# A change to a kernel

A Trainium2 kernel in raw Bass. Each change is traced through the code before it is run; then its result is given, and at the end why.

## The inputs

From the reference program:

~~~python
kernel_name = 'mk_decoder_preln_d1_seqx_r4_e7ee21'
~~~

The reference program's inputs, by name, type and shape:

~~~text
x: float32 [4, 1024, 256]
ctx_1024: float32 [4, 77, 256]
mask_BxSxS2_ik0: int32 [4, 1024, 77]
L0_attn_qkv_w: float32 [768, 256]
L0_attn_qkv_b: float32 [768]
L0_attn_out_w: float32 [256, 256]
L0_attn_out_b: float32 [256]
L0_xattn_Wq: float32 [256, 256]
L0_xattn_bq: float32 [256]
L0_xattn_Wk: float32 [256, 256]
L0_xattn_bk: float32 [256]
L0_xattn_Wv: float32 [256, 256]
L0_xattn_bv: float32 [256]
L0_xattn_Wo: float32 [256, 256]
L0_xattn_bo: float32 [256]
L0_ffn_index_b: int32 [512]
L0_ffn_index_t: int32 [512]
L0_ffn_sw1: float32 [128, 256]
L0_ffn_sb1: float32 [128]
L0_ffn_sw2: float32 [128, 256]
L0_ffn_sb2: float32 [128]
L0_ffn_sw3: float32 [256, 128]
L0_ffn_sb3: float32 [256]
L0_ffn_s_ln_g: float32 [128]
L0_ffn_s_ln_b: float32 [128]
L0_ffn_sg_w: float32 [1, 256]
L0_ffn_sg_b: float32 [1]
L0_ffn_eg_w: float32 [8, 256]
L0_ffn_eg_b: float32 [8]
L0_ffn_exp_bias: float32 [8]
L0_ffn_ew1: float32 [8, 128, 256]
L0_ffn_eb1: float32 [8, 128]
L0_ffn_ew2: float32 [8, 128, 256]
L0_ffn_eb2: float32 [8, 128]
L0_ffn_ew3: float32 [8, 256, 128]
L0_ffn_eb3: float32 [8, 256]
L0_ffn_sel_ln_g: float32 [128]
L0_ffn_sel_ln_b: float32 [128]
~~~

## The kernel

This version passes the check below. Parts that the changes do not touch are left out, as marked.

~~~python
from collections import namedtuple
from contextlib import ExitStack
import concourse.bass as bass
from concourse import mybir
F32 = mybir.dt.float32
BF16 = mybir.dt.bfloat16
I32 = mybir.dt.int32
U32 = mybir.dt.uint32
ALU = mybir.AluOpType
ACT = mybir.ActivationFunctionType
P = 128
NB, S, D = 4, 1024, 256
TPB = S // P
NT = NB * TPB
CH = D // P
NH, HD = 16, 16
HC = NH // CH
HV = HD + 1
# ... lines 19 to 23 left out
EPS = 1e-6
# ... lines 25 to 28 left out
GT = 4
NG = NT // GT
GW = GT * P
AHEAD = 8
# ... lines 33 to 36 left out
UNITS = (tuple(("F", g) for g in range(5)) + (("G", 0),) + tuple(("F", g) for g in range(5, NG - 1))
         + tuple(("M", k) for k in range(NMG)) + (("F", NG - 1),))
# ... lines 39 to 41 left out
FIRST_M = AT[("M", 0)]
BIAS_ROWS = 64 + NE
def wait(eng, sem, value):
    if value > 0:
        eng.wait_ge(sem, value)
def decoder_block(nc, A):
    ctx = ExitStack()
    with ctx:
        def sb(name, shape, dt=F32):
            return ctx.enter_context(nc.sbuf_tensor(name, shape, dt))
        def sem(name):
            return ctx.enter_context(nc.semaphore(name))
        ident = sb("ident", [P, P])
# ... lines 55 to 61 stand in the diff
        mean128 = sb("mean128", [P, P])
        zero1 = sb("zero1", [P, 1])
        w_qkv = sb("w_qkv", [P, CH, 3 * D])
# ... lines 65 to 115 left out
        h1 = sb("h1", [P, 2, D])
        h1t = sb("h1t", [P, 3, CH, GW])
        arena = sb("arena", [P, 3, 4 * CH * GW])
# ... lines 119 to 127 stand in the diff
        h2 = sb("h2", [P, 2, D])
        h2t = sb("h2t", [P, 2, CH, P])
        sc = sb("sc", [P, 2, KX])
# ... lines 131 to 140 left out
        def qpar(slot, ch, par):
# ... lines 142 to 148 left out
        def qkc(slot, ch):
            k = 2 * CH + CH * slot + ch
            return arena[:, 2, k * GW:(k + 1) * GW]
# ... lines 152 to 156 left out
        in_h = h1t[:, :, :, :].rearrange("p s c n -> p (s c n)")
# ... lines 158 to 223 left out
        sbank = [ctx.enter_context(nc.psum_tensor(f"sbank{i}", [P, 512], F32)) for i in range(RG)]
        bank = [ctx.enter_context(nc.psum_tensor(f"bank{i}", [P, 512], F32)) for i in range(4)]
        ident_in, consts_in, ones_set = sem("ident_in"), sem("consts_in"), sem("ones_set")
        w_qkv_in, b_qkv_in, w_attn_in, w_x_in, w_ffn_in, w_moe_in = (
            sem(f"{n}_in") for n in ("w_qkv", "b_qkv", "w_attn", "w_x", "w_ffn", "w_moe"))
        x_first = [sem(f"x_first{h}") for h in range(2)]
        x_in = [None] + [sem(f"x_in{g}") for g in range(1, NG)]
        mask_in = [sem(f"mask_in{g}") for g in range(2)]
# ... lines 232 to 243 stand in the diff
         init_dve, first_stat, mv_first_ready, u_ready, z_ready, zstat_done, zmv_ready, out_ready) = (
            sem(f"dve_{n}") for n in ("x1", "x2", "stat", "mv", "s_masked", "qk", "qkc", "ksum", "state",
                                      "v", "max", "nmx", "attn", "den", "rden", "rsum", "xmask", "prep",
                                      "init", "first_stat", "mv_first", "u", "z", "zstat", "zmv", "out"))
        (init_pool, s_pooled, ve_ready, rr_ready, nr_ready, h2_ready, x_biased, xbias_ready,
         first_chain, zve_ready, zr_ready, x2_biased) = (
            sem(f"pool_{n}") for n in ("init", "s", "ve", "rr", "nr", "h2", "x_biased", "xbias",
                                       "first", "zve", "zr", "x2_biased"))
        logit_pe, rank_pe, oht_pe, mxa_done, mztr_done, gbe_done = (
            sem(f"pe_g_{n}") for n in ("logit", "rank", "oht", "mxa", "mztr", "gbe"))
        elog_done, oht_ready, mth_ready, mzt_ready, pair_exp, hg_scaled = (
            sem(f"act_g_{n}") for n in ("elog", "oht", "mth", "mzt", "pair", "hg"))
        (idx_ready, cols_ready, g_stat, g_agg, logit_ready, gate_chain, onehot_ready, pair_ready,
         rank_read, slot_ready, block_ready, mu_ready, mz_ready, mstat_done, mzmv_ready, mzn_ready, ys_ready, gsh_ready,
         ga_ready, gb_ready, gout_ready) = (
            sem(f"dve_g_{n}") for n in ("idx", "cols", "stat", "agg", "logit", "gate", "onehot", "pair",
                                        "rank_read", "slot", "block", "mu", "mz", "mstat", "mzmv", "mzn", "ys", "gsh",
                                        "ga", "gb", "out"))
        h3_pooled, g_ve, g_nr, hg_ready, mve_ready, mr_ready = (
            sem(f"pool_g_{n}") for n in ("h3", "ve", "nr", "hg", "mve", "mr"))
        zeroed, placed = sem("zeroed"), sem("placed")
        hs_loaded = [sem(f"hs_loaded{k}") for k in range(NMG)]
        ys_stored = sem("ys_stored")
        gathered = sem("gathered")
        gathered_ys = [sem(f"gathered_ys{m}") for m in range(MT)]
        scattered = sem("scattered")
# ... lines 270 to 272 left out
        rows = A["rows"].rearrange("n (a d) -> (n a) d", a=2)[0:NT * P, :]
        rows_v = rows.rearrange("(t p) d -> t p d", p=P)
        rows_2 = A["rows"].rearrange("n (a d) -> (n a) d", a=2)
# ... lines 276 to 280 left out
        def tok(t):
            return slice((t % GT) * P, (t % GT + 1) * P)
        def starts(t):
            return t % TPB == 0
        def is_tile(t):
            return 0 <= t < NT
# ... lines 287 to 305 left out
        def _(sp):
# ... lines 307 to 331 left out
            sp.wait_ge(x1_ready, 1)
# ... lines 333 to 354 left out
            for n, (what, k) in enumerate(UNITS):
# ... lines 356 to 362 left out
                if what == "M":
                    store_ys(k)
            sp.wait_ge(out_stored, 16 * NG)
            sp.wait_ge(scattered, 16 * MT)
        @block.tensor
        def _(pe):
            def transpose(dst, src):
                return pe.transpose(dst, src, ident[:, :])
            def tr_h1(t, dst):
                wait(pe, h1_ready, t + 1)
                for ch in range(CH):
                    mm = transpose(dst[:, ch * P:(ch + 1) * P], h1[:, t % 2, ch * P:(ch + 1) * P])
                mm.then_inc(t1_done, 1)
            def qk_block(g, blk, dst):
                wait(pe, h1t_ready, GT * (g + 1))
                cb = BLOCKS[blk]
                for ch in range(CH):
                    mm = pe.matmul(dst[:, :], w_qkv[:, ch, cb * P:(cb + 1) * P], h1t[:, g % 3, ch, :],
                                   start=(ch == 0), stop=(ch == CH - 1))
                mm.then_inc(qk_done, 1)
            def values(t):
                wait(pe, h1t_ready, t + 1)
                for ch in range(CH):
                    mm = pe.matmul(bank[0][:, 0:D], h1t[:, (t // GT) % 3, ch, tok(t)], w_qkv[:, ch, 2 * D:3 * D],
                                   start=(ch == 0), stop=(ch == CH - 1))
                mm.then_inc(v_done, 1)
            def scores(t):
                slot = (t // GT) % 2
                wait(pe, qk_ready, 4 * (t // GT) + 2)
                wait(pe, qpar_ready, 4 * (t // GT + 1))
                wait(pe, s_masked, 2 * t)
                wait(pe, s_copied, 2 * t)
                for ch in range(CH):
                    for r in range(RG):
                        rows = slice(32 * r, 32 * r + 32)
                        both = sbank[r][:, 2 * ch * P:2 * (ch + 1) * P].rearrange("p (s n) -> p s n", s=2)
# ... lines 399 to 404 stand in the diff
                wait(pe, x2_ready, t - 2)
                wait(pe, state_ready, 2 * updates(t - 1) + 2)
                for ch in range(CH):
                    for r in range(RG):
                        rows = slice(32 * r, 32 * r + 32)
                        pe.matmul(bank[3][rows, ch * P:(ch + 1) * P],
                                  state[rows, (t - 1) % 3, ch, :, :].rearrange("p s e -> p (s e)"),
                                  qall(slot, ch)[rows, tok(t)], start=(ch == 0), stop=False, skip_group_check=True)
            def numerators(t):
                wait(pe, h1t_ready, min(t + 1 + AHEAD + 1, NT))
# ... lines 415 to 419 left out
                for ch in range(CH):
                    for par in range(2):
                        for r in range(RG):
                            head = HC * ch + 2 * r + par
                            v_of = vp[:, t % 3, head // 2, 32 * par:32 * par + 32]
                            mm = pe.matmul(bank[3][32 * r:32 * r + 32, ch * P:(ch + 1) * P], v_of,
                                           s_t[:, r, 2 * ch + par, :], start=(first and ch + par == 0),
                                           stop=(ch + par == 2), skip_group_check=True)
                mm.then_inc(num_done, 1)
            def step(pe, i):
                K, M, B, F, V = i, i - 1, i - 3, i + AHEAD, i + 1
                g = i // GT + 1
                if is_tile(B):
                    wait(pe, h2_ready, B + 1)
                    wait(pe, pt_ready, B)
# ... lines 435 to 446 stand in the diff
                        wait(pe, h2t_ready, B + 1)
# ... lines 448 to 469 stand in the diff
                    wait(pe, h2t_ready, B + 1)
                    off = (B // TPB) * KX
                    for ch in range(CH):
# ... lines 473 to 478 stand in the diff
                    from_state(M)
                if is_tile(M):
                    numerators(M)
                if is_tile(K) and (K + 1) % TPB:
                    wait(pe, ktok_ready, K + 1)
                    wait(pe, x2_ready, i - 3)
                    wait(pe, h1t_ready, min(i + AHEAD + 1, NT))
                    wait(pe, v_ready, K + 1)
                    for ch in range(CH):
                        for r in range(RG):
                            col = D + ch * 2 * HD
                            v_of = vp[:, K % 3, RG * ch + r, :].rearrange("p (s e) -> p s e", s=2)[:, :, 0:HD]
                            mm = pe.matmul(bank[3][32 * r:32 * r + 32, col:col + 2 * HD],
                                           k_tok[:, K % 2, ch * P + 32 * r:ch * P + 32 * r + 32], v_of,
# ... lines 493 to 508 stand in the diff
                if i >= NT:
                    to_features(pe, i - NT)
                if is_tile(M):
                    wait(pe, attn_ready, M + 1)
                    if is_tile(V):
                        wait(pe, v_ready, V + 1)
                    for ch in range(CH):
                        mm = pe.matmul(bank[0][:, 0:D], attn_t[:, M % 2, ch, :], w_out[:, ch, :],
                                       start=(ch == 0), stop=(ch == CH - 1))
                    mm.then_inc(out_done, 1)
                if is_tile(B):
                    wait(pe, pt_ready, B + 1)
                    if is_tile(M):
                        wait(pe, attn_ready, M + 1)
                    if is_tile(K):
                        wait(pe, state_ready, 2 * updates(K + 1))
                    pe.matmul(bank[3][:, 0:D], prob_t[:, B % 2, :], w_value[0:KX, B // TPB, :], start=True, stop=True)\
                        .then_inc(px_done, 1)
                if i >= NT:
                    y_products(pe, i - NT - 2)
            def prep(pe):
                pe.wait_ge(w_x_in, 16 * 7)
                pe.wait_ge(qk_ready, 4)
                for n, (w, out) in enumerate(((w_xk, 0), (w_xv, 2))):
                    for fo in range(CH):
# ... lines 534 to 536 left out
                        mm.then_inc(prep_pe, 1)
                    if n == 0:
                        for t in range(AHEAD - 2, AHEAD):
                            wait(pe, h1t_ready, t - 1)
                            tr_h1(t, bank[2 + t % 2])
                for eo in range(CH):
                    pe.wait_ge(prep_act, 2)
# ... lines 544 to 546 left out
                    mm.then_inc(prep_pe, 1)
                pe.wait_ge(prep_act, 4)
                pe.wait_ge(prep_dve, 1)
                for fc in range(CH):
# ... lines 551 to 556 stand in the diff
                    for i in range(2):
                        bt = 2 * pr + i
                        for fc in range(CH):
                            mm = pe.matmul(sbank[3 - 3 * pr][0:KX, i * D:(i + 1) * D], xv_t[:, fc, bt * KX:(bt + 1) * KX],
                                           w_xo[:, fc, :], start=(fc == 0), stop=(fc == CH - 1))
                    mm.then_inc(prep_pe, 1)
                pe.wait_ge(prep_act, 6)
                pe.wait_ge(prep_dve, 3)
                pe.matmul(sbank[1][:, 0:D], lnb_wide[:, :], w_3[:, :], start=True, stop=False, skip_group_check=True)
                pe.matmul(sbank[1][:, D:2 * D], mean128[:, :], w_3c[:, :], start=False, stop=True,
                          skip_group_check=True).then_inc(prep_pe, 1)
            def to_features(pe, n):
# ... lines 569 to 572 left out
                if kind(n) == "F":
                    wait(pe, s_masked, 2 * NT)
                    wait(pe, s_copied, 2 * NT)
# ... lines 576 to 591 left out
                mm.then_inc(t3_done, 1)
            def gate_products(pe, n, half, expert=None):
                if not 0 <= n < NU:
                    return
                if half == 0:
# ... lines 597 to 599 left out
                    wait(pe, mz_ready, 2 * ahead(n, "M"))
                if is_dense(n):
# ... lines 602 to 604 left out
                    mm.then_inc((x1_done, x12_done)[half], 1)
                else:
# ... lines 607 to 615 left out
                    mm.then_inc((mxa_done, x12_done)[half], 1)
# ... lines 617 to 625 left out
            def y_products(pe, n, expert=None):
                if not 0 <= n < NU:
                    return
                if is_dense(n):
                    wait(pe, x1_ready, NT)
                    wait(pe, rdt_ready, NT)
                    wait(pe, pt_ready, NT)
                    wait(pe, z_ready, dense(n) + 1)
                    wait(pe, zmv_ready, GT * dense(n))
                    wait(pe, mzt_ready, ahead(n, "M"))
                    for j in range(GT):
                        mm = transpose(bank[0][:, j * P:(j + 1) * P], z_t[:, n % 2, j * P:(j + 1) * P])
                    mm.then_inc(ztr_done, 1)
# ... lines 639 to 642 left out
                wait(pe, ys_ready, min(GT * ahead(n, "M"), NBLK))
                for j in range(size(n)):
# ... lines 645 to 648 left out
                    pe.matmul(bank[1 + j // 2][:, (j % 2) * D:(j % 2 + 1) * D], z_t[:, n % 2, j * P:(j + 1) * P],
                              w, start=True, stop=True).then_inc(y_done, 1)
# ... lines 651 to 660 left out
            def route_ranks(pe):
# ... lines 662 to 665 left out
                pe.matmul(bank[3][:, 0:MT * NE], causal16[:, :], flat16, start=True, stop=False, skip_group_check=True)
                for m in range(MT - 1):
                    later = onehot16[:, m:m + 1, :].to_broadcast([P, MT - 1 - m, NE])
                    pe.matmul(bank[3][:, (m + 1) * NE:MT * NE], ones16[:, :], later, start=False, stop=False,
                              skip_group_check=True)
                for m in range(MT):
                    mm = pe.matmul(bank[3][:, MT * NE:(MT + 1) * NE], ones16[:, :], onehot16[:, m, :], start=False,
                                   stop=(m == MT - 1), skip_group_check=True)
# ... lines 674 to 687 left out
            for n in range(20):
                pe.matmul(sbank[3][:, :], ones16[:, :], ones16[:, 0:1].to_broadcast([P, 512]), start=True, stop=True)
            pe.wait_ge(ident_in, 16)
            for t in range(GT):
                wait(pe, h1t_ready, t - 1)
# ... lines 693 to 695 left out
                qk_block(0, blk, sbank[blk])
            values(0)
            for t in range(GT, AHEAD - 2):
# ... lines 699 to 705 stand in the diff
            for i in range(NT + 4):
                step(pe, i)
            for q in range(3, FIRST_M - 1):
# ... lines 709 to 733 left out
        def _(act):
            def copy(dst, src):
                return act.activation(dst, src, ACT.Copy)
            def flat(t):
                return t.rearrange("p c n -> p (c n)")
            def norm_h1(t, mean_rstd, rstd):
                wait(act, t1_done, t - 1)
                act.activation(h1[:, t % 2, :], x[:, t, :], ACT.Identity, bias=mean_rstd, scale=rstd)\
                    .then_inc(h1_ready, 1)
            def evict_h1(t, src):
                wait(act, t1_done, t + 1)
                copy(h1t[:, (t // GT) % 3, :, tok(t)], src[:, 0:D].rearrange("p (c n) -> p c n", c=CH))\
                    .then_inc(h1t_ready, 1)
            def parities(g, ch):
                for par in range(2):
                    wait(act, qk_ready, 4 * g + 3 + ch)
                    wait(act, s_done, GT * (g - 1))
                    act.activation(qpar(g % 2, ch, par), qall(g % 2, ch), ACT.Identity, scale=parity[:, par:par + 1])\
                        .then_inc(qpar_ready, 1)
            def step(act, i):
                K, M, B, F = i, i - 1, i - 3, i + AHEAD
                g, blk = i // GT + 1, i % GT
                if is_tile(M):
                    for r in range(2):
                        wait(act, s_done, M + 1)
                        wait(act, num_done, M)
                        copy(flat(s_t[:, r, :, :]), sbank[r][:, :]).then_inc(s_copied, 1)
                if is_tile(B):
# ... lines 762 to 767 stand in the diff
                    if i == 0:
                        act.wait_ge(first_chain, 16)
                        norm_h1(F, nr_first[:, AHEAD:AHEAD + 1], r_first[:, AHEAD:AHEAD + 1])
# ... lines 771 to 773 left out
                if is_tile(K):
                    wait(act, ktr_done, K + 1)
                    wait(act, st_done, updates(K - 1))
# ... lines 777 to 787 stand in the diff
                    wait(act, nmx_ready, B + 1)
                    wait(act, ptr_done, B - 1)
# ... lines 790 to 799 stand in the diff
                    copy(prob_t[:, B % 2, :], bank[1][0:KX, 0:P]).then_inc(pt_ready, 1)
                if i == NT - 2:
                    norm_h3(0)
# ... lines 803 to 805 left out
            def prep(act):
                act.wait_ge(w_x_in, 16 * 7)
                for n, (dst, i) in enumerate(((xk_t, 1), (xv_t, 2))):
                    for fo in range(CH):
                        act.wait_ge(prep_pe, 2 * n + fo + 1)
                        act.activation(dst[:, fo, :], sbank[2 * n + fo][:, 0:NB * KX], ACT.Identity,
                                       bias=b_xqkv[:, i, fo:fo + 1]).then_inc(prep_act, 1)
                for eo in range(CH):
                    act.wait_ge(prep_pe, 5 + eo)
# ... lines 815 to 820 stand in the diff
                G = UNITS[n][1]
                for j in range(2):
                    t = GT * G + j
# ... lines 824 to 826 left out
                    if G:
                        wait(act, t3_done, AT[("F", G - 1)] + 1)
# ... lines 829 to 836 left out
            def evict_features(n):
                if 0 <= n < NU:
                    for ch in range(CH):
                        wait(act, t3_done, n + 1)
                        wait(act, x12_done, n - 1)
                        copy(h3t[:, n % 2, ch, 0:P * size(n)], sbank[ch][:, 0:P * size(n)]).then_inc(h3t_ready, 1)
            def gates(n, half):
                if is_dense(n):
                    if half == 0:
                        d = dense(n)
                        wait(act, x1_done, d + 1)
# ... lines 848 to 852 left out
                elif is_moe(n):
                    k = UNITS[n][1]
                    own = slice(2 * half, min(2 * half + 2, size(n)))
                    if half == 0:
                        act.wait_ge(mxa_done, k + 1)
                    else:
                        act.wait_ge(x12_done, n + 1)
                    wait(act, mu_ready, 2 * k + half - 1)
                    x1 = sbank[2 + half][:, :].rearrange("p (b s n) -> p b s n", b=2, s=2)[:, 0:own.stop - own.start, 0, :]
                    act.activation(m_th[:, own, :], x1, ACT.Tanh, scale=0.5).then_inc(mth_ready, 1)
            def evict_z(n):
                if is_moe(n):
                    wait(act, mztr_done, UNITS[n][1] + 1)
                    wait(act, y_done, rows_ahead(n - 1))
# ... lines 867 to 872 left out
            act.dma_start(own_wide[:, :], A["own_head"]).then_inc(consts_in, 16)
# ... lines 874 to 891 left out
            for q in range(3, NU + 1):
                if q == FIRST_M:
                    evict_features(q)
                if q == GATHERED + 2:
                    act.wait_ge(oht_pe, 1)
                    copy(flat(onehot_t), bank[3][0:NE, 0:MT * P]).then_inc(oht_ready, 1)
# ... lines 898 to 912 left out
        def _(dve):
            def heads(t):
                return t.rearrange("p (a s e) -> p a s e", s=2, e=HD)
            def qk_evict(n, src):
# ... lines 917 to 922 left out
                dve.tensor_scalar(dst, src[:, :], b_qk[:, cb:cb + 1], EPS, ALU.add, ALU.max).then_inc(qk_ready, 1)
            def v_evict(t):
                wait(dve, v_done, t + 1)
                wait(dve, num_done, t - 2)
                v_of = vp[:, t % 3].rearrange("p a (s e) -> p a s e", s=2)[:, :, :, 0:HD]
                dve.tensor_tensor(v_of, heads(bank[0][:, 0:D]), heads(b_v[:, :]), ALU.add).then_inc(v_ready, 1)
            def sum_keys(g, ch):
                wait(dve, qk_ready, 4 * g + ch + 1)
                wait(dve, ksum_ready, 2 * g + ch - 1)
                wait(dve, qkc_ready, 2 * g - 2)
                before = 0.0 if g % 2 == 0 else ksum((g - 1) % 2, ch)[:, GW - 1:GW]
                dve.tensor_tensor_scan(ksum(g % 2, ch), kt(g % 2, ch), zero1[:, 0:1].to_broadcast([P, GW]), before,
                                       ALU.add, ALU.add).then_inc(ksum_ready, 1)
# ... lines 936 to 942 stand in the diff
                wait(dve, st_done, u + 1)
                wait(dve, num_done, t - 2)
                wait(dve, state_ready, 2 * u)
                added = bank[3][:, D:D + CH * 2 * HD].rearrange("p (c s e) -> p c s e", c=CH, s=2)
                for par in range(2):
                    own = parity[:, par:par + 1]
                    now = state[:, t % 3, :, par, :]
                    if starts(t):
                        dve.tensor_scalar(now, added[:, :, par, :], own, None, ALU.mult).then_inc(state_ready, 1)
                    else:
                        dve.scalar_tensor_tensor(out=now, in0=added[:, :, par, :], scalar=own,
                                                 in1=state[:, (t - 1) % 3, :, par, :], op0=ALU.mult, op1=ALU.add)\
                            .then_inc(state_ready, 1)
            def step(dve, i):
                K, M, X1, B, X2, V, L = i, i - 1, i - 2, i - 3, i - 4, i + 1, i + AHEAD + 1
                g = i // GT + 1
                if is_tile(X1):
                    wait(dve, out_done, X1 + 1)
                    wait(dve, x_biased, X1 + 1)
                    dve.tensor_tensor(x[:, X1, :], bank[0][:, 0:D], x[:, X1, :], ALU.add).then_inc(x1_ready, 1)
# ... lines 963 to 967 left out
                if is_tile(X2):
                    norms.append((2, X2))
                    wait(dve, px_done, X2 + 1)
# ... lines 971 to 975 left out
                if is_tile(M):
                    for r in range(2, RG):
                        wait(dve, s_done, M + 1)
                        wait(dve, num_done, M)
                        dve.tensor_tensor(s_t[:, r, :, :], sbank[r][:, :].rearrange("p (s q) -> p s q", s=4),
                                          causal[:, :].unsqueeze(1).to_broadcast([P, 4, P]), ALU.mult)\
# ... lines 982 to 995 stand in the diff
                    elif k == 1:
                        wait(dve, x1_ready, t + 1)
                    else:
# ... lines 999 to 1003 left out
                if is_tile(V):
                    v_evict(V)
# ... lines 1006 to 1010 left out
                if i % GT == 0 and i // GT < NG:
# ... lines 1012 to 1016 left out
                if is_tile(B):
                    dve.wait_ge(init_pool, 1)
                    dve.wait_ge(sc_done, B + 1)
                    wait(dve, exp_done, B - 1)
# ... lines 1021 to 1027 left out
                if is_tile(M):
                    wait(dve, num_done, M + 1)
                    wait(dve, rdt_ready, M + 1)
                    if is_tile(K):
                        wait(dve, st_done, updates(K + 1))
                    wait(dve, out_done, M - 1)
                    dve.tensor_tensor(attn_t[:, M % 2, :, :].rearrange("p c n -> p (c n)"), bank[3][:, 0:D],
                                      rden_t[:, M % 2, :], ALU.mult).then_inc(attn_ready, 1)
                if is_tile(K) and (K + 1) % TPB:
                    new_state(K)
# ... lines 1038 to 1043 stand in the diff
                    y_evict(i - NT - 3)
                    gated(i - NT - 1)
                if g < NG:
                    if i % GT in (1, 2):
# ... lines 1048 to 1051 left out
            def prep(dve):
                dve.wait_ge(w_x_in, 16 * 7)
                dve.tensor_copy(bq_wide[:, :, :], b_xqkv[:, 0, :].unsqueeze(2).to_broadcast([P, CH, P]))\
                    .then_inc(prep_dve, 1)
                dve.wait_ge(w_ffn_in, 16 * 7)
                dve.tensor_copy(lnb_wide[:, :], ln_b[:, 0:1].to_broadcast([P, P])).then_inc(prep_dve, 1)
                dve.tensor_scalar(hb_1[:, :], b_12[:, 0:1], 0.5, None, ALU.mult)
                dve.tensor_scalar(w_3c[:, :], w_3[:, :], ln_g[:, 0:1], None, ALU.mult).then_inc(prep_dve, 1)
                for pr in range(2):
                    dve.wait_ge(prep_pe, 8 + pr)
# ... lines 1062 to 1065 left out
                dve.wait_ge(prep_pe, 10)
                dve.tensor_tensor(y_bias[:, :], sbank[1][:, 0:D], b_3[:, :], ALU.add)
                dve.tensor_tensor(w_3c[:, :], w_3c[:, :], sbank[1][:, D:2 * D], ALU.subtract).then_inc(prep_dve, 1)
            def y_evict(n):
                if not 0 <= n < NU:
                    return
                for j in range(size(n)):
                    y = bank[1 + j // 2][:, (j % 2) * D:(j % 2 + 1) * D]
                    wait(dve, y_done, rows_ahead(n) + min(j + 2 - j % 2, size(n)))
# ... lines 1075 to 1087 left out
            def gated(n):
                if is_dense(n):
# ... lines 1090 to 1093 left out
                    wait(dve, x12_done, n + 1)
                    wait(dve, u_ready, d + 1)
                    wait(dve, y_done, rows_ahead(n - 1))
                    dve.scalar_tensor_tensor(out=z_t[:, n % 2, :], in0=sbank[3][:, :], scalar=b_12[:, 1:2], in1=hx,
                                             op0=ALU.add, op1=ALU.mult).then_inc(z_ready, 1)
                elif is_moe(n):
                    k = UNITS[n][1]
                    for half in range(2):
                        own = slice(2 * half, min(2 * half + 2, size(n)))
                        x12 = sbank[2 + half][:, :].rearrange("p (b s n) -> p b s n", b=2, s=2)[:, 0:own.stop - own.start]
                        dve.wait_ge(mth_ready, 2 * k + half + 1)
                        wait(dve, mz_ready, 2 * k + half - 1)
                        dve.scalar_tensor_tensor(out=m_u[:, own, :], in0=m_th[:, own, :], scalar=1.0,
                                                 in1=x12[:, :, 0, :], op0=ALU.add, op1=ALU.mult).then_inc(mu_ready, 1)
# ... lines 1108 to 1110 left out
                        dve.scalar_tensor_tensor(out=m_z[:, own, :], in0=x12[:, :, 1, :], scalar=0.5,
                                                 in1=m_u[:, own, :], op0=ALU.mult, op1=ALU.mult).then_inc(mz_ready, 1)
# ... lines 1113 to 1128 left out
            def z_variance(n):
                if is_dense(n):
                    d = dense(n)
                    for j in range(GT):
                        wait(dve, ztr_done, d + 1)
# ... lines 1134 to 1139 left out
            def expert_constants():
# ... lines 1141 to 1144 left out
                dve.tensor_tensor_scan(iota12[:, :], zero1[:, 0:1].to_broadcast([P, 12]),
                                       one1[:, 0:1].to_broadcast([P, 12]), -1.0, ALU.add, ALU.add).then_inc(cols_ready, 1)
# ... lines 1147 to 1150 left out
            def split_biases():
                rows = slice(0, BIAS_ROWS)
# ... lines 1153 to 1177 left out
            def choose_experts():
                dve.wait_ge(elog_done, 1)
                then_wait(dve.tensor_scalar(e_log1[:, :, :], e_log[:, :, :], 1.0, None, ALU.add))
                then_wait(dve.reciprocal(score[:, :, :], e_log1[:, :, :]))
# ... lines 1182 to 1190 left out
                then_wait(dve.tensor_tensor(onehot[:, :, :], iota8[:, :].unsqueeze(1).to_broadcast([P, MT, NE]),
                                            best_f[:, :].unsqueeze(2).to_broadcast([P, MT, NE]), ALU.is_equal))
                dve.tensor_copy(onehot16[:, :, :], onehot[:, :, :]).then_inc(onehot_ready, 1)
            def choose_slots():
# ... lines 1195 to 1197 left out
                then_wait(dve.tensor_tensor(over[:, :, :], total.unsqueeze(2).to_broadcast([P, NE, MT]),
                                            iota128[:, :].unsqueeze(1).to_broadcast([P, NE, MT]), ALU.is_gt))
                then_wait(dve.tensor_reduce(blocks[:, :], over[:, :, :], mybir.AxisListType.X, ALU.add))
                then_wait(dve.tensor_tensor_scan(end_block[:, :], blocks[:, :], zero1[:, 0:1].to_broadcast([P, NE]), 0.0,
# ... lines 1202 to 1212 left out
            def map_blocks():
                then_wait(dve.tensor_tensor(past[:, :, :], iota12[:, 0:NBLK].unsqueeze(2).to_broadcast([P, NBLK, NE]),
# ... lines 1215 to 1218 left out
                rows = slice(0, BIAS_ROWS)
                then_wait(dve.tensor_tensor(block_oh[:, :, :], iota8[rows, :].unsqueeze(1).to_broadcast([BIAS_ROWS, NBLK, NE]),
# ... lines 1221 to 1233 left out
            def weights():
                dve.wait_ge(pair_exp, 1)
                then_wait(dve.tensor_reduce(pair_sum[:, :], pair_e[:, :, :], mybir.AxisListType.X, ALU.add))
                then_wait(dve.reciprocal(pair_r[:, :], pair_sum[:, :]))
                then_wait(dve.tensor_tensor(mix[:, :, :], pair_e[:, :, :],
                                            pair_r[:, :].unsqueeze(2).to_broadcast([P, MT, 2]), ALU.mult))
# ... lines 1240 to 1264 left out
            for t in range(GT):
                dve.wait_ge(t1_done, t + 1)
                dve.tensor_copy(h1t[:, 0, :, tok(t)], bank[2 + t % 2][:, 0:D].rearrange("p (c n) -> p c n", c=CH))\
                    .then_inc(h1t_ready, 1)
            dve.wait_ge(b_qkv_in, 16 * 2)
            dve.tensor_scalar(b_qk[:, :], b_qk[:, :], EPS, None, ALU.add).then_inc(init_dve, 1)
            first_stats_of(GT, AHEAD)
            dve.wait_ge(init_dve, 1)
# ... lines 1273 to 1278 left out
            for ch in range(CH):
                by_queries(0, ch)
            first_stats_of(AHEAD, AHEAD + 1)
# ... lines 1282 to 1289 stand in the diff
            for i in range(NT + 4):
                step(dve, i)
            z_variance(1)
# ... lines 1293 to 1320 left out
        def _(pool):
# ... lines 1322 to 1336 left out
            def step(pool, i):
                K, M, X1, X2, L = i, i - 1, i - 2, i - 4, i + AHEAD + 1
                if is_tile(M):
                    for r in range(2):
                        wait(pool, s_copied, 2 * M + r + 1)
# ... lines 1342 to 1352 left out
                if is_tile(X1):
                    wait(pool, t2_done, X1 - 1)
                    wait(pool, x1_ready, X1 + 1)
                    pool.tensor_scalar(h2[:, X1 % 2, :], x[:, X1, :], nm[:, i, 1:2], rr[:, i, 1:2], ALU.add, ALU.mult)\
                        .then_inc(h2_ready, 1)
                if is_tile(K):
                    wait(pool, h1_ready, K + 1)
                    pool.tensor_tensor(x[:, K, :], x[:, K, :], b_out[:, :], ALU.add).then_inc(x_biased, 1)
                if i % GT == 0 and i // GT < NG:
                    G = i // GT
                    if G == 0:
                        pool.wait_ge(prep_act, 7)
# ... lines 1365 to 1369 left out
            def norm_h3(n):
# ... lines 1371 to 1373 left out
                for j in range(2, GT):
# ... lines 1375 to 1378 left out
                    if G:
                        wait(pool, t3_done, AT[("F", G - 1)] + 1)
# ... lines 1381 to 1484 left out
def kernel(**inputs):
# ... lines 1486 to 1491 left out
    both = lambda n, axis=1: np.concatenate([a[n + "1"], a[n + "2"]], axis=axis)
# ... lines 1493 to 1530 left out
    A = {k: nc.dram_tensor(f"in_{k}", v.shape, mybir.dt.from_np(v.dtype), kind="ExternalInput").ap()
         for k, v in arrays.items()}
    A["rows"] = nc.dram_tensor("rows", (NB * S, 2 * D), F32, kind="Internal").ap()
    A["out"] = nc.dram_tensor("out_0", (NB * S, D), F32, kind="ExternalOutput").ap()
# ... lines 1535 to 1537 left out
~~~

## The check

Each version is built for the chip and then run in the instruction-level simulator with its race detector on. The run must end, and the outputs must be finite and agree with the reference within bounds. A version can fail by a data race, a semaphore race, a deadlock, NaN or inf, wrong values, a read of memory that it has not written, or a refusal by the build. The simulator fills memory that was never written with NaN and refuses most reads of bytes that still belong to an earlier tile.

## Change 1, to the kernel above

~~~diff
--- before.py
+++ after.py
@@ -55,7 +55,8 @@
         ident16 = sb("ident16", [P, P], BF16)
         causal = sb("causal", [P, P])
         own_wide = sb("own_wide", [P, HC * HV])
-        head8 = sb("head8", [P, HC])
+        to_heads = sb("to_heads", [P, CH, P])
+        to_feats = sb("to_feats", [P, CH, P])
         parity = sb("parity", [P, 2])
         iota8 = sb("iota8", [P, NE])
         neg_half = sb("neg_half", [P, 4])
@@ -119,9 +120,8 @@
         vp = sb("vp", [P, 3, NH // 2, 96])
         k_tok = sb("k_tok", [P, 2, D])
         state = sb("state", [P, 3, CH, 2, HD])
-        den = sb("den", [P, NH])
-        rden = sb("rden", [P, 2, NH])
-        rdx = sb("rdx", [P, D])
+        den = sb("den", [P, P])
+        rden = sb("rden", [P, P])
         rden_t = sb("rden_t", [P, 2, D])
         s_t = sb("s_t", [P, RG, 4, P])
         attn_t = sb("attn_t", [P, 2, CH, P])
@@ -232,12 +232,12 @@
         rows_stored = [sem(f"rows_stored{g}") for g in range(NG)]
         out_stored = sem("out_stored")
         (t1_done, qk_done, v_done, s_done, ktr_done, st_done, t2_done, sc_done, num_done, den_done, ptr_done,
-         rdt_done, out_done, px_done, prep_pe, t3_done, x1_done, x12_done, ztr_done, y_done) = (
+         rdt_done, out_done, px_done, prep_pe, tab_done, t3_done, x1_done, x12_done, ztr_done, y_done) = (
             sem(f"pe_{n}") for n in ("t1", "qk", "v", "s", "ktr", "st", "t2", "xscore", "num", "den", "ptr",
-                                     "rdt", "out", "px", "prep", "t3", "x1", "x12", "ztr", "y"))
-        (s_copied, h1_ready, h1t_ready, ktok_ready, qpar_ready, h2t_ready, exp_done, pt_ready, rdx_ready,
+                                     "rdt", "out", "px", "prep", "tab", "t3", "x1", "x12", "ztr", "y"))
+        (s_copied, h1_ready, h1t_ready, ktok_ready, qpar_ready, h2t_ready, exp_done, pt_ready,
          rdt_ready, prep_act, h3_ready, h3t_ready, hx_ready, th_ready) = (
-            sem(f"act_{n}") for n in ("s", "h1", "h1t", "ktok", "qpar", "h2t", "exp", "pt", "rdx", "rdt",
+            sem(f"act_{n}") for n in ("s", "h1", "h1t", "ktok", "qpar", "h2t", "exp", "pt", "rdt",
                                       "prep", "h3", "h3t", "hx", "th"))
         (x1_ready, x2_ready, stat_done, mv_ready, s_masked, qk_ready, qkc_ready, ksum_ready, state_ready,
          v_ready, max_done, nmx_ready, attn_ready, den_ready, rden_ready, rsum_done, xmask_ready, prep_dve,
@@ -399,6 +399,24 @@
                         mm = pe.matmul(both, kt(slot, ch)[rows, tok(t)], qpair(slot, ch)[rows, :, tok(t)],
                                        start=True, stop=True)
                 mm.then_inc(s_done, 1)
+            def denominators(g):
+                wait(pe, qkc_ready, 2 * g + 2)
+                wait(pe, den_ready, g)
+                wait(pe, rdt_ready, GT * g - 1)
+                for ch in range(CH):
+                    for j in range(GT):
+                        mm = pe.matmul(bank[2][32 * j:32 * j + 32, D:D + P], to_heads[:, ch, 0:32],
+                                       qkc(g % 2, ch)[:, tok(j)], start=(ch == 0), stop=(ch == CH - 1),
+                                       skip_group_check=True)
+                mm.then_inc(den_done, 1)
+            def spread(t):
+                wait(pe, rden_ready, t // GT + 1)
+                wait(pe, rdt_ready, t)
+                rows = slice(32 * (t % GT), 32 * (t % GT) + 32)
+                for ch in range(CH):
+                    mm = pe.matmul(bank[2][:, ch * P:(ch + 1) * P], to_feats[rows, ch, :], rden[rows, :],
+                                   start=(ch == 0), stop=(ch == CH - 1), skip_group_check=True)
+                mm.then_inc(rdt_done, 1)
             def from_state(t):
                 slot = (t // GT) % 2
                 wait(pe, h1t_ready, min(t + 1 + AHEAD + 1, NT))
@@ -435,12 +453,18 @@
                     for ch in range(CH):
                         mm = transpose(bank[1][:, ch * P:(ch + 1) * P], h2[:, B % 2, ch * P:(ch + 1) * P])
                     mm.then_inc(t2_done, 1)
+                if is_tile(K) and K % GT == 0:
+                    denominators(K // GT)
+                if is_tile(M):
+                    spread(M)
                 if g < NG:
                     wait(pe, x1_ready, i - 1)
                     wait(pe, v_ready, i + 1)
                     qk_block(g, i % GT, bank[0])
                 if i > NT:
                     gate_products(pe, i - NT - 1, 0)
+                if i == 0:
+                    pe.wait_ge(prep_act, 8)
                 if is_tile(K):
                     wait(pe, qk_ready, 4 * (K // GT) + 2)
                     if is_tile(B):
@@ -448,22 +472,11 @@
                     for ch in range(CH):
                         mm = transpose(bank[1][:, ch * P:(ch + 1) * P], kt((K // GT) % 2, ch)[:, tok(K)])
                     mm.then_inc(ktr_done, 1)
-                if is_tile(K):
-                    wait(pe, qkc_ready, 2 * (K // GT) + 2)
-                    wait(pe, rdt_ready, K)
-                    for ch in range(CH):
-                        mm = pe.matmul(bank[2][:, ch * HC:(ch + 1) * HC], qkc((K // GT) % 2, ch)[:, tok(K)], head8[:, :],
-                                       start=(ch == 0), stop=(ch == CH - 1), skip_group_check=True)
-                    mm.then_inc(den_done, 1)
                 if is_tile(F):
                     wait(pe, x2_ready, i - 3)
                     wait(pe, attn_ready, M)
                     wait(pe, state_ready, 2 * updates(K))
                     tr_h1(F, bank[3])
-                if is_tile(V):
-                    wait(pe, qk_ready, min(4 * NG, 4 * g + i % GT + 1))
-                    wait(pe, x1_ready, i - 1)
-                    values(V)
                 if is_tile(B):
                     if is_tile(K):
                         wait(pe, ktok_ready, K + 1)
@@ -473,6 +486,10 @@
                         mm = pe.matmul(bank[1][:, 0:KX], h2t[:, B % 2, ch, :], w_score[:, ch, off:off + KX],
                                        start=(ch == 0), stop=(ch == CH - 1))
                     mm.then_inc(sc_done, 1)
+                if is_tile(V):
+                    wait(pe, qk_ready, min(4 * NG, 4 * g + i % GT + 1))
+                    wait(pe, x1_ready, i - 1)
+                    values(V)
                 if i > NT:
                     gate_products(pe, i - NT - 1, 1)
                 if is_tile(M) and not starts(M):
@@ -493,16 +510,9 @@
                                            start=True, stop=True, skip_group_check=True)
                     mm.then_inc(st_done, 1)
                 if i == 0:
-                    pe.wait_ge(prep_act, 7)
                     pe.wait_ge(prep_dve, 6)
                 if is_tile(K):
                     scores(K)
-                if is_tile(K):
-                    wait(pe, rdx_ready, K + 1)
-                    wait(pe, den_ready, K + 1)
-                    for ch in range(CH):
-                        mm = transpose(bank[2][:, ch * P:(ch + 1) * P], rdx[:, ch * P:(ch + 1) * P])
-                    mm.then_inc(rdt_done, 1)
                 if is_tile(B):
                     wait(pe, exp_done, B + 1)
                     transpose(bank[1][0:KX, 0:P], prob[:, B % 2, :]).then_inc(ptr_done, 1)
@@ -551,6 +561,10 @@
                     mm = pe.matmul(sbank[2][:, 0:NB * KX], bq_wide[:, fc, :], xk_t[:, fc, :],
                                    start=(fc == 0), stop=(fc == CH - 1))
                 mm.then_inc(prep_pe, 1)
+                pe.wait_ge(init_dve, 5)
+                for ch in range(CH):
+                    mm = transpose(bank[1][:, ch * P:(ch + 1) * P], to_heads[:, ch, :])
+                mm.then_inc(tab_done, 1)
                 for pr in range(2):
                     if pr:
                         pe.wait_ge(prep_act, 5)
@@ -699,7 +713,6 @@
                 wait(pe, h1t_ready, t - 1)
                 tr_h1(t, bank[2 + t % 2])
             prep(pe)
-            pe.wait_ge(init_dve, 3)
             pe.wait_ge(w_attn_in, 16 * 2)
             pe.wait_ge(consts_in, 16 * 4)
             pe.wait_ge(h1t_ready, AHEAD)
@@ -762,6 +775,10 @@
                     wait(act, t2_done, B + 1)
                     wait(act, sc_done, B - 1)
                     copy(flat(h2t[:, B % 2]), bank[1][:, 0:D]).then_inc(h2t_ready, 1)
+                if is_tile(M):
+                    wait(act, rdt_done, M + 1)
+                    wait(act, attn_ready, M - 1)
+                    copy(rden_t[:, M % 2, :], bank[2][:, 0:D]).then_inc(rdt_ready, 1)
                 if i > NT:
                     gates(i - NT - 1, 0)
                 if is_tile(F):
@@ -777,11 +794,6 @@
                     copy(k_tok[:, K % 2, :], bank[1][:, 0:D]).then_inc(ktok_ready, 1)
                 if is_tile(F):
                     evict_h1(F, bank[3])
-                if is_tile(K):
-                    wait(act, rden_ready, K + 1)
-                    wait(act, rdt_done, K)
-                    copy(rdx[:, :].rearrange("p (h e) -> p h e", e=HD),
-                         rden[:, K % 2, :].unsqueeze(2).to_broadcast([P, NH, HD])).then_inc(rdx_ready, 1)
                 if g < NG and blk >= 2:
                     parities(g, blk - 2)
                 if is_tile(B):
@@ -790,10 +802,6 @@
                     wait(act, rsum_done, B - 1)
                     act.activation(prob[:, B % 2, :], sc[:, B % 2, :], ACT.Exp, bias=nmx[:, B % 2:B % 2 + 1], scale=XSCALE,
                                    accum_out=psum_[:, B % 2:B % 2 + 1]).then_inc(exp_done, 1)
-                if is_tile(K):
-                    wait(act, rdt_done, K + 1)
-                    wait(act, attn_ready, K - 1)
-                    copy(rden_t[:, K % 2, :], bank[2][:, 0:D]).then_inc(rdt_ready, 1)
                 if is_tile(B):
                     wait(act, ptr_done, B + 1)
                     wait(act, px_done, B - 1)
@@ -815,6 +823,8 @@
                     copy(w_score[:, eo, :], sbank[eo][:, 0:NB * KX]).then_inc(prep_act, 1)
                 act.wait_ge(prep_pe, 7)
                 copy(c_score[:, :], sbank[2][:, 0:NB * KX]).then_inc(prep_act, 1)
+                act.wait_ge(tab_done, 1)
+                copy(to_feats[:, :, :].rearrange("p c n -> p (c n)"), bank[1][:, 0:D]).then_inc(prep_act, 1)
             def norm_h3(n):
                 if kind(n) != "F":
                     return
@@ -936,7 +946,7 @@
             def by_queries(g, ch):
                 wait(dve, qk_ready, 4 * g + 3 + ch)
                 wait(dve, ksum_ready, 2 * g + ch + 1)
-                wait(dve, den_done, GT * (g - 1))
+                wait(dve, den_done, g - 1)
                 dve.tensor_tensor(qkc(g % 2, ch), ksum(g % 2, ch), qall(g % 2, ch), ALU.mult).then_inc(qkc_ready, 1)
             def new_state(t):
                 u = updates(t)
@@ -982,14 +992,6 @@
                             .then_inc(s_masked, 1)
                 if g < NG:
                     qk_evict(4 * g + i % GT, bank[0])
-                if is_tile(K):
-                    wait(dve, den_done, K + 1)
-                    wait(dve, rden_ready, K)
-                    dve.tensor_scalar(den[:, :], bank[2][:, 0:NH], EPS, None, ALU.max).then_inc(den_ready, 1)
-                if is_tile(K):
-                    wait(dve, den_ready, K + 1)
-                    wait(dve, rdx_ready, K - 1)
-                    dve.reciprocal(rden[:, K % 2, :], den[:, :]).then_inc(rden_ready, 1)
                 for k, t in norms:
                     if k == 0:
                         wait(dve, x_in[t // GT], 16)
@@ -1038,6 +1040,13 @@
                 if is_tile(B):
                     wait(dve, exp_done, B + 1)
                     dve.reciprocal(rsum[:, B % 2:B % 2 + 1], psum_[:, B % 2:B % 2 + 1]).then_inc(rsum_done, 1)
+                if is_tile(K) and K % GT == 0:
+                    wait(dve, den_done, K // GT + 1)
+                    wait(dve, rdt_ready, K)
+                    wait(dve, rden_ready, K // GT)
+                    dve.tensor_scalar(den[:, :], bank[2][:, D:D + P], EPS, None, ALU.max).then_inc(den_ready, 1)
+                    dve.wait_ge(den_ready, K // GT + 1)
+                    dve.reciprocal(rden[:, :], den[:, :]).then_inc(rden_ready, 1)
                 if i >= NT:
                     if i == NT + 1:
                         expert_constants()
@@ -1282,8 +1291,12 @@
             dve.wait_ge(consts_in, 16 * 4)
             dve.wait_ge(ident_in, 16)
             dve.tensor_copy(ident16[:, :], ident[:, :]).then_inc(init_dve, 1)
-            dve.tensor_copy(head8[:, :], own_wide[:, :].rearrange("p (h v) -> p h v", h=HC)[:, :, HD])\
-                .then_inc(init_dve, 1)
+            dve.memset(to_heads[:, :, :], 0.0).then_inc(init_dve, 1)
+            dve.wait_ge(init_dve, 3)
+            own = own_wide[:, :].rearrange("p (h v) -> p h v", h=HC)[:, :, HD].unsqueeze(1).to_broadcast([P, GT, HC])
+            for ch in range(CH):
+                rows_of = to_heads[:, ch, :].rearrange("p (j h) -> p j h", j=GT)[:, :, HC * ch:HC * (ch + 1)]
+                dve.tensor_copy(rows_of, own).then_inc(init_dve, 1)
             prep(dve)
             dve.wait_ge(mask_in[0], 16)
             dve.wait_ge(mask_in[1], 16)
~~~

### Trace

1. Diff hunks in order.
- Tables: `head8` goes; `to_heads`, `to_feats` [128,2,128] come.
- `den`, `rden` become [128,128]; `rdx` goes.
- Semaphores: `tab_done` added, `rdx_ready` removed.
- PE: new `denominators(g)` (bank[2] columns 256:384) and `spread(t)` (bank[2] 0:256), both early in the step; `prep_act` wait becomes 8 and moves; old den and rdx products go; `values(V)` moves behind the cross scores.
- PE prep: `to_heads` transposed into bank[1]; `init_dve` wait 5 replaces 3.
- ACT: `rden_t` copy now for M and earlier; `rdx` copy goes; prep copies `to_feats`.
- DVE: `by_queries` waits `den_done, g - 1`; max and reciprocal run once per four tiles, at the end of the step; init builds `to_heads`.

2. Space and names. Added: 1024+1024+512+512 = 3072 bytes per partition. Removed: 32+64+128+1024 = 1248. Growth is 1824 bytes; the total cannot be formed from the printed lines. The semaphore count is unchanged, one out and one in.

3. Is `to_heads` written before use? `init_dve`: b_qk 1, ident16 2, memset 3, copies 4 and 5. The copies follow `dve.wait_ge(init_dve, 3)`, on DVE's own increments. Each view is [128,4,32] cut to columns 8ch..8ch+8, giving [128,4,8], and `own` broadcasts [128,8] to [128,4,8]. PE waits for 5 before the transposes, and `denominators(0)` is later on PE. The wait on 5 also covers what 3 covered.

4. Can that wait hang? PE already waited for `prep_dve` 1, which DVE issues inside `prep(dve)`, after the init copies. So value 5 does not depend on later PE work. ACT reaches `tab_done` after `prep_pe` 7, which PE increments before the transposes. `prep_act` counts 4 + 2 + 1 + 1 = 8. Pool's wait for 7 is still met by the c_score copy.

5. bank[1] in prep: the transposes write it and ACT reads it. The next printed bank[1] writer is the key transpose at i=0, and `pe.wait_ge(prep_act, 8)` stands directly before it. The t2 transposes need B>=0, so i>=3. Printed prologue products use sbank, bank[0] and bank[2 + t % 2]. `to_feats` is first read by `spread(0)` at i=1, behind the same wait.

6. Arithmetic of `denominators`. lhsT is [128,32], rhs [128,128], output 32x128 at partition 32j. Row 32j+8ch+h receives head 8ch+h of tile j; rows 16..31 of each quadrant receive zeros. With ch outermost, are the start flags harmful? Each j has its own quadrant; `start` at ch=0 clears only that quadrant, as the Trainium skill's PSUM page states, and ch=1 accumulates there. All 128 rows are written, so `den` is complete. Zero rows become 1e-6, then 1e6.

7. Arithmetic of `spread`. `to_feats[32j+c, ch, f]` equals `to_heads[f, ch, 32j+c]`. K=32 at start partition 0, 32, 64 or 96 on both operands; M=128, N=128. Rows 16..31 contribute 0 times 1e6, which is 0. The result is feature by token, ch at ch*128, the layout `attn_t` multiplies with bank[3]. ch=0 clears the bank's bits and ch=1 overwrites at its clear columns. Clearing leaves the data in 256:384 intact, and no group is open there.

8. bank[2] conflicts, g=0. i=0: `denominators(0)` follows `h1t_ready, AHEAD`, so the prologue transposes in bank[2] are evicted. DVE waits `den_done` 1, reads, and makes `rden_ready` 1. `spread(0)` at i=1 waits for `rden_ready` 1. ACT copies after `rdt_done` 1.

9. Middle, g=3, i=12. PE waits `den_ready` 3 and `rdt_ready` 11, so tile 10's copy is over. Then `spread(11)` waits `rden_ready` 3 and `rdt_ready` 11, and reads the old `rden`. DVE waits `den_done` 4 and `rdt_ready` 12: ACT has copied tile 11, so neither PE nor ACT is in bank[2] and the old `rden` has been consumed. `spread(12)` waits `rden_ready` 4. Could the full-row products and row tile 3 of `spread(11)` overlap in bank[2]? A K=128 product occupies every row group, row group 3 included, so these are not two disjoint row tiles. Successive spreads on different row tiles are separated by `rdt_ready`.

10. Last trips. i=28 makes group 7 and `rden_ready` 8. `spread(31)` runs at i=32 with wait 8 and `rdt_ready` reaches 32. `y_products` waits for exactly NT before using bank[2]. Any left-out wait on `den_done` or `den_ready` cannot be checked.

11. Slots. `by_queries(g)` overwrites the qkc slot of g-2, and `den_done` g-1 means group g-2 is finished. `den` is rewritten after `rden_ready` g, so its reader is over; the reciprocal waits `den_ready` g+1. `rden_t` slot M%2 waits `attn_ready` M-1, so attn of M-2 is done.

12. Cycle search at i=12. PE needs qkc of group 3. Its qk blocks are evicted by DVE step 11. The exact call lies in left-out lines, but the removed DVE wait on `den_done`, right after `qk_evict`, needed the same qkc, and `qk_evict` itself takes its block from PE. DVE's earlier waits in step 12 (`out_done` 11, `s_done` 12) come from PE step 11. ACT's rden copy needs only PE's early `spread(11)`. DVE attn needs `rdt_ready` 12, available; DVE's max at the step's end needs the same 12. PE step 13 then needs DVE step 12's end, which needs PE step 12 alone.

13. Moved `values(V)`. The sc products now precede it and wait `ktok_ready` K+1. ACT's printed waits for that copy, `ktr_done` and `st_done, updates(K - 1)`, do not need this step's values. DVE evicts V before it waits `sc_done`; both arrive from PE in order, sc first, and sc does not need DVE's v eviction. bank[0] keeps its waits on `qk_ready` and `x1_ready`.

14. Removed waits. The `prep_act` wait moved earlier, so it still covers the sbanks before `scores(0)`. The old `rdx` users are gone together. bank[2] is legal for PE writes and for ACT and DVE reads.

15. Weighing. The riskiest new access is DVE's read of bank[2] 256:384 between the spreads; `wait(dve, rdt_ready, K)` on one side and `wait(pe, rden_ready, t // GT + 1)` on the other close it. What remains is hidden waits and the unknown space total. The forecast is that the version passes.

Verdict before the run: it passes the check (chance of passing: 85 in 100).

### Result

The version passed the check.

## Why change 1 passed

A near version failed with a data race:

~~~text
PsumBankConflict: PSUM bank conflict (core 0): PE WRITE(bank1) and the earlier Activation READ(bank1) both use PSUM bank 5, partitions 0-31, and nothing orders them: the earlier instruction is Activation instruction #32 and engine PE is only synchronized with Activation instructions through #30.
Prior Instruction I-4130 : ACT Activation wait:S[pe_tab]>=1 out=[dt.float32@to_feats_set:[[256, 128], [1, 256]]] in=[dt.float32@bank1_set:[[512, 128], [1, 256]], 0, 1, 0] func=ActivationFunctionType.Copy  update:S[act_prep]++1
[cut]
~~~

From that version to this one:

~~~diff
--- before.py
+++ after.py
@@ -411,6 +411,4 @@
                 mm.then_inc(den_done, 1)
             def spread(t):
-                if t == 0:
-                    pe.wait_ge(prep_act, 8)
                 wait(pe, rden_ready, t // GT + 1)
                 wait(pe, rdt_ready, t)
@@ -466,4 +464,6 @@
                 if i > NT:
                     gate_products(pe, i - NT - 1, 0)
+                if i == 0:
+                    pe.wait_ge(prep_act, 8)
                 if is_tile(K):
                     wait(pe, qk_ready, 4 * (K // GT) + 2)
@@ -511,5 +511,4 @@
                     mm.then_inc(st_done, 1)
                 if i == 0:
-                    pe.wait_ge(prep_act, 7)
                     pe.wait_ge(prep_dve, 6)
                 if is_tile(K):
~~~

The easiest place to break is `bank[1]` at the handover from prep to the main loop. The added prep code transposes `to_heads` into `bank[1]`, and ACT copies it to `to_feats` as the eighth `prep_act` increment (4 + 2 + 1 + 1). At i = 0 PE transposes keys into the same bank. `pe.wait_ge(prep_act, 8)` stands directly before that block, so the copy is complete before the write.

The near version took the 8 wait only inside `spread` at `t == 0`, reached at i = 1, and waited for 7 at i = 0 after the key transposes. Its message names I-4130: an ACT copy into `to_feats` that reads `bank1` after `S[pe_tab]>=1` and increments `act_prep`. PE was synchronized with ACT only through #30, while the copy is #32. The PE writer is not named; likely it is the key transpose, since `t2` needs i >= 3.

The rule comes from the message and agrees with the Trainium skill's PSUM page: two engines on one bank and quadrant need an ordering, a read against a write included. A wait placed for the reader of `to_feats` orders that read, but comes too late for the reuse of `bank[1]`.

The trace in hindsight. The forecast was right. Step 5 decided it: it names the next `bank[1]` writer and the wait in front of it, and step 4 counts `prep_act` to 8 correctly. Step 12 is false twice. "ACT's rden copy needs only PE's early `spread(11)`": it also waits `attn_ready` 10. "which needs PE step 12 alone": the DVE end also waits `rdt_ready` 12, given by ACT's copy of tile 11. Neither makes a cycle. Step 15 ranked `bank[2]` as riskiest; the near run broke `bank[1]`. Steps 2, 5, 10 and 12 rest partly on left-out lines. The pass settles the space total, the hidden waits and the deadlock doubt in the simulator. Step 9's row-group argument for `bank[2]` is an inference, not run on a chip.

To carry over. When a prep stage gains a table passed through a PSUM bank, place the wait for the evicting copy before the next writer of that bank, and check its count there, not only before the first reader of the table.
